# A change to a kernel

A Trainium2 kernel in raw Bass. Each change is traced through the code before it is run; then its result is given, and at the end why.

## The inputs

From the reference program:

~~~python
kernel_name = 'mk_adaln_ffn_d2_seqx_r8_ae1ce8'
~~~

The reference program's inputs, by name, type and shape:

~~~text
x: float32 [64, 32, 512]
cond_128: float32 [64, 128]
fside_S_0: float32 [32]
L0_cond_W0: float32 [128, 128]
L0_cond_b0: float32 [128]
L0_cond_W1: float32 [128, 128]
L0_cond_b1: float32 [128]
L0_cond_W2: float32 [128, 8]
L0_cond_b2: float32 [8]
L0_cond_weight: float32 [8, 32, 32, 1]
L0_cond_bias_k: float32 [8, 32]
L0_ffn_gate_q: int32 [1376, 512]
L0_ffn_gate_scale: float32 [1376]
L0_ffn_gate_A: float32 [512, 32]
L0_ffn_gate_B: float32 [32, 1376]
L0_ffn_up_q: int32 [1376, 512]
L0_ffn_up_scale: float32 [1376]
L0_ffn_up_A: float32 [512, 32]
L0_ffn_up_B: float32 [32, 1376]
L0_ffn_down_q: int32 [512, 1376]
L0_ffn_down_scale: float32 [512]
L0_ffn_down_A: float32 [1376, 32]
L0_ffn_down_B: float32 [32, 512]
L1_cond_weight: float32 [32, 8, 9]
L1_cond_c_weight: float32 [32, 128]
L1_ffn_weight: float32 [512, 512]
~~~

## The kernel

This version passes the check below. Parts that the changes do not touch are left out, as marked.

~~~python
from contextlib import ExitStack
from concourse import mybir
F32 = mybir.dt.float32
F32R = mybir.dt.float32r
BF16 = mybir.dt.bfloat16
I32 = mybir.dt.int32
ACT = mybir.ActivationFunctionType
ALU = mybir.AluOpType
AX_X = mybir.AxisListType.X
AX_XY = mybir.AxisListType.XY
P = 128
B, S, H = 64, 32, 512
TOKENS = B * S
I = 1376
R = 32
EXPERTS = 8
TAPS, PAD = 9, 4
CONV_GROUPS = 4
Q_ZERO, Q_STEP, LR_SCALE = 7.5, 0.005, 0.02
FP8_MAX, AMAX_MIN = 448.0, 1e-12
HC = H // P
HALF = H // 2
IC = -(-I // P)
GROUPS = TOKENS // P
GB = P // S
TILE = 512
TILES = TOKENS // TILE
TG = TILE // P
PHASES = 16
PLACES = H // PHASES
EDGE = 2 * PAD
CG = S // CONV_GROUPS
PAIRS = CONV_GROUPS // 2
STEPS = ((4, 6, 6),) + ((8, 8),) * (TILES - 2) + ((8, 6, 2),)
RING = 8
# ... lines 36 to 43 stand in the diff
LATE = GROUPS - TG
ACCUMULATED = (0, 1, 2, 3)
FUSED = (4, 5, 6, 8, 9, 12, 13)
# ... lines 47 to 55 left out
LAST_BANKS = (3, 5)
LAST_COLUMNS = TILE // 2
W_SPREAD = 5
# ... lines 59 to 71 stand in the diff
          lr_a, lr_b, down_q, down_s, down_a, down_b, conv_w, ctx_w, fside, ffn_w,
          batch_mask, ident_in, turned, edges, ffn_turned, bias_row, lr_b_rows, out):
    with ExitStack() as ctx:
        def sb(name, shape, dt, stack=ctx):
            return stack.enter_context(nc.sbuf_tensor(name, shape, dt))
        def sem(name):
            return ctx.enter_context(nc.semaphore(name))
        ps = ctx.enter_context(nc.psum_tensor("ps", [P, 8, 512], F32))
# ... lines 80 to 85 left out
        mix_kept = sb("mix_kept", [P, H], F32)
        diag = sb("diag", [P, P], F32)
        ident = sb("ident", [P, P], F32)
# ... lines 89 to 97 left out
        lr_a_w = sb("lr_a_w", [P, HC, 2, 2, R], F32R)
        down_sb = sb("down_sb", [P, H], F32)
        agg_b = sb("agg_b", [P, TOKENS], F32)
        mix = sb("mix", [P, GROUPS, P], F32)
# ... lines 102 to 106 left out
        s_sum = sb("s_sum", [P, 2, R], F32)
        ident_r = sb("ident_r", [P, P], F32R)
        t4d = sb("t4d", [P, TILE], F32R)
        phase1 = ExitStack()
        gate_w = sb("gate_w", [P, HC * I], F32R, phase1)
        up_w = sb("up_w", [P, HC * I], F32R, phase1)
        h_hi = sb("h_hi", [P, IC, TILE], F32R, phase1)
# ... lines 114 to 132 stand in the diff
        att_bias = sb("att_bias", [P, TILE // S, S], F32, early)
        pad_small = sb("pad_small", [P, SPARE], F32, early)
        stage_lr_a = sb("stage_lr_a", [P, HC, 2, R], F32, early)
# ... lines 136 to 142 stand in the diff
        lr_b_parts = sb("lr_b_parts", [P, 2, 2, LRC], F32R, early)
        warm_ones = sb("warm_ones", [P, TILE], BF16, early)
        pad_lr = sb("pad_lr", [P, 2 * I + H - 6 * LRC - TILE // 2], F32, early)
# ... lines 146 to 154 stand in the diff
        t16 = sb("t16", [P, TILES, PHASES, P], BF16, phase2)
        m16 = sb("m16", [P, 2, 2 * H], BF16, phase2)
        v_plus = sb("v_plus", [P, 2, 2 * H], F32, phase2)
# ... lines 158 to 160 left out
        def plain(ap):
            return ap.bitcast(F32)
# ... lines 163 to 201 left out
        logit_mm = sem("logit_mm")
        soft = sem("soft")
        exp_done = sem("exp_done")
# ... lines 205 to 212 stand in the diff
        aggb_mm, aggb_ready = sem("aggb_mm"), sem("aggb_ready")
        row_mm, row_ready, row_stored, row_in = sem("row_mm"), sem("row_ready"), sem("row_stored"), sem("row_in")
        ctx_mm, ctx_sum = sem("ctx_mm"), sem("ctx_sum")
# ... lines 216 to 218 left out
        lra_hi, lra_ready = sem("lra_hi"), sem("lra_ready")
# ... lines 220 to 328 left out
        def part_rows(p, m, v):
            return p[(2 * m + v) * R:(2 * m + v + 1) * R]
        def out_rows(g):
# ... lines 332 to 341 stand in the diff
            rows = x_nat[:, g, :].rearrange("p (k n) -> p k n", n=PLACES)
            engine.dma_start(turned[t].rearrange("p (k g n) -> p k g n", g=TG, n=PLACES)[:, :, gi, :],
                             rows).then_inc(done, 16)
            edge = edges[t].rearrange("p (k g n) -> p k g n", g=TG, n=PLACES)[:, :, gi, :]
            for at, into, of in ((0, 1, 0), (PAD, 0, 1)):
                engine.dma_start(edge[:, at:at + PAD, into:into + PLACES - 1],
                                 rows[:, at:at + PAD, of:of + PLACES - 1]).then_inc(done, 16)
        block = ctx.enter_context(nc.Block())
        @block.sync
        def _(sp):
            sp.dma_start(cond_in_sb[:], cond_pack).then_inc(cond_in, 16)
            sp.dma_start(cond_w_sb[:], cond_w).then_inc(mixw_in, 16)
            sp.dma_start(cond_w_left[:], cond_w_rest).then_inc(mixw_in, 16)
            sp.dma_start(ident[:], ident_in).then_inc(ident_loaded, 16)
            sp.dma_start(bias_k_sb[:], bias_k).then_inc(bias_k_in, 16)
            sp.dma_start(stage_lr_b[:].rearrange("p m n -> p (m n)"), lr_b).then_inc(lrb_in, 16)
            sp.dma_start(x_nat[:, 0:TG, :], x_tile(x, 0)).then_inc(x_in[0], 16)
            sp.dma_start(stage_lr_a[:].rearrange("p c m r -> p (c m r)"), lr_a).then_inc(lr_in, 16)
# ... lines 360 to 372 left out
            sp.dma_start(lr_b_rows.rearrange("m v r (c n) -> (r c) m v n", n=LRC),
                         plain(lr_b_parts[:])).then_inc(lrb_stored, 16)
# ... lines 375 to 393 left out
            for t in range(TILES):
                sp.dma_start(edges[t].rearrange("p (k q) -> p k q", q=P),
                             zeros[:].unsqueeze(1).to_broadcast([P, EDGE, P])).then_inc(edge_zero, 16)
# ... lines 397 to 416 left out
            for g in range(LATE):
                if g == LATE - 1:
                    sp.wait_ge(cond_mm, TILES * HC)
# ... lines 420 to 424 left out
            sp.wait_ge(wq_step, W_STEPS * HC)
# ... lines 426 to 447 left out
        def _(pe):
            mm = nc.tensor.matmul
            def keep_clock(n):
                for _ in range(n):
                    mm(ps[:, 7, :], warm_ones[:, 0:P], warm_ones[:], start=True, stop=True)
            pe.wait_ge(const_set, 2)
            keep_clock(WARM[0])
            pe.wait_ge(cond_in, 16)
            mm(ps[:, 0, 0:B], w0_sb, cond_sb, start=True, stop=True).then_inc(h0_mm, 1)
            keep_clock(WARM[1])
            pe.wait_ge(h0_act, 1)
            mm(ps[:, 1, 0:B], w1_sb, h0[:], start=True, stop=True).then_inc(h1_mm, 1)
            keep_clock(WARM[2])
            pe.wait_ge(h1_act, 1)
            mm(ps[0:B, 2, 0:EXPERTS], h1[:], w2_sb, start=True, stop=True).then_inc(logit_mm, 1)
# ... lines 463 to 478 stand in the diff
            def condition(t):
# ... lines 480 to 487 stand in the diff
                    last.then_inc(cond_mm, 1)
            def down_turn(t, j):
# ... lines 490 to 492 left out
                mm(ps[:, 5 + 2 * (j % 2), 0:P], s4[:, n % 2, :], ident_r[:], start=True, stop=True).then_inc(turn_mm, 1)
# ... lines 494 to 505 left out
            def down(t, j):
# ... lines 507 to 512 left out
                for ic in range(IC):
# ... lines 514 to 524 left out
                    for part in (h_hi, h_lo):
                        first, end = ic == 0 and part is h_hi, ic == IC - 1 and part is h_lo
                        for m in range(2):
                            last = mm(ps[:, 4 + 2 * (j % 2) + m, 0:HALF + R], part[0:k, ic, j * P:(j + 1) * P],
                                      down_w[0:k, ic, m, :], start=first, stop=end)
                last.then_inc(down_mm, 1)
# ... lines 531 to 533 left out
            def quantised_part(t, ic, m, c, part):
# ... lines 535 to 538 left out
                last = mm(ps[0:k, bank(ic, 2 * m), :], w[:, H * ic + c * k:H * ic + (c + 1) * k], part[:, c, :],
                          start=c == 0 and part is x1_hi, stop=c == HC - 1 and part is x1_lo)
                if c == HC - 1 and part is x1_lo:
                    last.then_inc(q_mm, 1)
# ... lines 543 to 551 left out
            def spread(col, to, mm_sem):
                mm(to, amax[:, col:col + 1].to_broadcast([P, P]), ident[:], start=True, stop=True).then_inc(mm_sem, 1)
            def convolve(n):
# ... lines 555 to 563 left out
                to = ps[:, n % CONV_BANKS, :]
                for c in range(CONV_GROUPS):
                    mm(to[:, c * P:(c + 1) * P], xt[n % XT][:, c, :], conv_wt[:, c, :], start=c == 0, stop=False)
                for r in range(PAIRS):
                    last = mm(to.rearrange("p (c q) -> p c q", q=P)[:, 2 * r:2 * r + 2, 0:EDGE * CG],
# ... lines 569 to 571 left out
                if n in BIAS_ON_PE:
                    last = mm(to.rearrange("p (c f o) -> p c f o", c=CONV_GROUPS, f=PHASES),
# ... lines 574 to 577 left out
                last.then_inc(conv_mm, 1)
            def convolve_last():
# ... lines 580 to 582 left out
                for r in range(PAIRS):
                    to = last_half(r)
                    mm(to.rearrange("p (c f o) -> p c f o", c=2, f=PHASES), ctx_pick[:],
                       ctx_rhs[:, n, r * 2 * CG:(r + 1) * 2 * CG].rearrange("p (c o) -> p c o", o=CG).unsqueeze(
                           2).to_broadcast([P, 2, PHASES, CG]), start=True, stop=False)
                    for c in range(2):
                        mm(to[:, c * P:(c + 1) * P], xt[n % XT][:, 2 * r + c, :], conv_wt[:, 2 * r + c, :],
                           start=False, stop=False)
# ... lines 591 to 597 stand in the diff
                pe.wait_ge(ctx_in, 3 * 16)
                for m in range(2):
                    last = mm(ps[m * B:(m + 1) * B, 3, 0:S], cond_sb, stage_ctx_w[:], start=True, stop=True)
                last.then_inc(ctx_mm, 1)
            for t in range(TILES):
                for c in range(HC):
                    pe.wait_ge(x1_hi_ready, t * HC + c + 1)
                    if t == 0:
                        quantised_part(0, 0, 0, c, x1_hi)
                        quantised_part(0, 0, 1, c, x1_hi)
                        if c == 0:
                            pe.wait_ge(lra_ready, 1)
                        low_rank_a(c, x1_hi)
                        quantised_part(0, 1, 0, c, x1_hi)
                    pe.wait_ge(x1_lo_ready, t * HC + c + 1)
                    if t > 0:
                        low_rank_a(c, x1_hi)
                    last = low_rank_a(c, x1_lo)
                    if c == HC - 1:
                        last.then_inc(p_mm, 1)
                    if t > 0 and c == HC - 1:
                        down_turn(t - 1, TG - 1)
                    if t == 0 and c == HC - 1:
                        mm(ps[0:B, FIRST_BANK[0], 0:S], att_t[:], bias_k_sb[:], start=True, stop=True).then_inc(row_mm, 1)
# ... lines 622 to 664 left out
                            pe.wait_ge(w_steps, 1)
                        pe.wait_ge((g_ready, u_ready)[m], t * IC + ic - 1)
                        low_rank(t, ic, m)
# ... lines 668 to 675 stand in the diff
                if n == 0:
                    down_turn(TILES - 1, TG - 1)
                if n == 1:
                    down_low_rank(TILES - 1, TG - 1)
            def keep_clock_late(n):
                for _ in range(n):
                    mm(ps[:, 7, :], t16[:, 0, 0, :], flat(t16[:, 0, 0:TG, :]), start=True, stop=True)
# ... lines 683 to 690 left out
            def add_input(g):
                if g >= 8:
                    wait_evicted(pe, g - 8)
                mm(ps[:, g % 8, :], diag[:], x_nat[:, g, :], start=True, stop=False).then_inc(add_mm, 1)
# ... lines 695 to 701 left out
            for n, (t, f0, k) in enumerate(steps):
# ... lines 703 to 709 left out
                for f in range(f0, f0 + k):
                    for gi in range(TG):
                        rows = slice(gi * PLACES, (gi + 1) * PLACES)
                        last = mm(ps[:, (t * TG + gi) % 8, :], q_fp8[rows, n % BUFS, (f - f0) * P:(f - f0 + 1) * P],
                                  ffn_rows[2 * f // PHASES][rows, f % (PHASES // 2), :],
                                  start=f == 0 and not fused(t * TG + gi), stop=f == PHASES - 1)
                        if f == f0 + k - 1:
                            last.then_inc(ffn_mm, 1)
# ... lines 718 to 720 left out
        def _(act):
            copy, activation = ACT.Copy, nc.scalar.activation
# ... lines 723 to 728 left out
            activation(h0[:], ps[:, 0, 0:B], ACT.Gelu, bias=b0_sb).then_inc(h0_act, 1)
            act.wait_ge(h1_mm, 1)
            activation(h1[:], ps[:, 1, 0:B], ACT.Gelu, bias=b1_sb).then_inc(h1_act, 1)
            load_table(1, ACT.Exp)
            act.wait_ge(soft, 2)
# ... lines 734 to 747 stand in the diff
            def split_mixed(t):
                for c in range(HC):
                    split_high(t, c)
            def swap_parts(t):
                act.wait_ge(p_mm, t + 1)
                for m in range(2):
                    for v in range(2):
# ... lines 755 to 773 stand in the diff
                activation(down_b4[:], stage_down_b[:], copy).then_inc(down_hi, 1)
                activation(ident_r[:], ident[:], copy)
            def repeated_high(t):
                for m, rows in enumerate(high_rows):
                    act.wait_ge(p_sum_ready, 2 * t + m + 1)
                    activation(t4[m][rows], p_sum[rows], copy).then_inc(t4_hi_ready, 1)
            def context_high():
                act.wait_ge(ctx_sum, 1)
                activation(ctx_parts[:], y_buf[:, 0, 0:S], copy).then_inc(ctx_hi, 1)
            def convolution_high():
                act.wait_ge(conv_in, 16)
                act.wait_ge(ctx_in, 3 * 16)
                activation(ctx_pick[:], stage_mask[:, GROUPS:], copy).then_inc(ctx_ready, 1)
# ... lines 787 to 793 left out
            def keep_turned(t, j):
                n = t * TG + j
                act.wait_ge(turn_mm, n + 1)
                activation(t4d[:, j * P:(j + 1) * P], ps[:, 5 + 2 * (j % 2), 0:P], copy).then_inc(t4d_ready, 1)
            def h_high(t, ic):
# ... lines 799 to 801 left out
                activation(h_hi[0:k, ic, :], a_buf[0:k, ic % 2, :], copy).then_inc(h_hi_ready, 1)
# ... lines 803 to 807 left out
            def conv_evict(n):
                act.wait_ge(conv_mm, n + 1)
                act.wait_ge(amax_ready, n + 1)
                activation(conv_columns(n), conv_bank(n), copy).then_inc(z_act, 1)
            def conv_evict_raw(n):
                act.wait_ge(conv_mm, n + 1)
                activation(conv_columns(n), conv_bank(n), copy).then_inc(z_raw, 1)
            def conv_evict_last():
                n = GROUPS - 1
                for r in range(PAIRS):
                    act.wait_ge(conv_half, r + 1)
                    act.wait_ge(amax_ready, n + r + 1)
                    last = activation(conv_columns(n)[:, :, 2 * r:2 * r + 2, :],
                                      last_half(r).rearrange("p (c f o) -> p f c o", c=2, f=PHASES), copy)
                last.then_inc(z_act, 1)
            def unit_diagonal():
                act.wait_ge(w_steps, 6)
                activation(diag[:], ident[:], copy, scale=w_unit_inv).then_inc(diag_unit, 1)
            for t in range(TILES):
# ... lines 827 to 832 left out
                for ic in range(IC):
# ... lines 834 to 845 left out
                    activation(b_buf[0:k, ic % 2, :], ps[0:k, bank(ic, 2), :], copy,
# ... lines 847 to 851 left out
                    if ic == 1 and t == 0:
                        context_high()
                    if ic == 3 and t == 0:
# ... lines 855 to 862 stand in the diff
                            act.wait_ge(w_steps, 6)
                        else:
                            act.wait_ge(wq_step, (c - 1) * W_STEPS + 1)
                        activation(w_abs16, ffn_f[:, c * H:(c + 1) * H], ACT.Abs,
# ... lines 867 to 873 stand in the diff
                    sum_high(t, j)
                    if j == 2 and t < TILES - 1:
# ... lines 876 to 914 left out
            activation(out_scale, x_max, copy, scale=w_unit).then_inc(out_scale_ready, 1)
# ... lines 916 to 918 left out
            for g in range(GROUPS):
# ... lines 920 to 923 left out
                if moved_by_act(g):
# ... lines 925 to 927 left out
                    activation(x_nat[:, g, :], ps[:, g % 8, :], copy, scale=out_scale).then_inc(o_act, 1)
            wait_evicted(act, LATE + 1)
# ... lines 930 to 940 stand in the diff
            nc.gpsimd.dma_start(bias_row, row_sb).then_inc(row_stored, 16)
            for t in range(TILES):
                for ic in range(IC):
                    n = t * IC + ic
                    k = width(ic)
                    if t > 0:
                        pool.wait_ge(h_hi_ready, n + 1)
                        nc.gpsimd.tensor_tensor(h_lo[0:k, ic, :], a_buf[0:k, ic % 2, :], plain(h_hi[0:k, ic, :]),
                                                ALU.subtract).then_inc(h_lo_ready, 1)
# ... lines 950 to 955 left out
                for j in range(TG if t + 1 < TILES else TG - 1):
                    n = t * TG + j
                    pool.wait_ge(y_ready, n + 1)
                    nc.gpsimd.tensor_tensor(x_nat[:, n, :], y_buf[:, j % 2, :], x_nat[:, n, :],
                                            ALU.add).then_inc(x2_ready, 1)
            pool.wait_ge(bias_kept, 1)
            for n in BIAS_BY_POOL:
                pool.wait_ge(z_raw, counted(n, BIAS_BY_POOL))
                nc.gpsimd.tensor_tensor(conv_columns(n), conv_columns(n), slot_bias(n), ALU.add).then_inc(z_pool, 1)
            pool.wait_ge(diag_unit, 1)
            pool.wait_ge(x_steps, 2)
            nc.gpsimd.tensor_scalar(diag[:], diag[:], x_inv, None, ALU.mult).then_inc(diag_ready, 1)
            pool.wait_ge(x2_out, len(ACCUMULATED) * 16)
            for g in ACCUMULATED:
                wait_evicted(pool, g)
                nc.gpsimd.dma_start(out_rows(g), x_nat[:, g, :], accum_op=ALU.add).then_inc(out_added, 16)
        @block.vector
        def _(dve):
            v = nc.vector
            v.memset(ones[:], 1.0).then_inc(const_set, 1)
            v.memset(minus_min, -ROUND_MIN)
            for floor in (X_MAX, W_ALL - 1):
                v.memset(amax[:, floor:floor + 1], AMAX_MIN).then_inc(floor_set, 1)
            v.memset(warm_ones[:], 1.0).then_inc(const_set, 1)
            dve.wait_ge(mixw_in, 2 * 16)
            v.tensor_copy(cond_w_hi[:], cond_w_sb[:]).then_inc(mixw_hi, 1)
            dve.wait_ge(cond_in, 16)
            dve.wait_ge(mixw_hi, 1)
            v.scalar_tensor_tensor(cond_w_parts[:].rearrange("k o p -> k (o p)"), plain(cond_w_hi[:]), w_sign,
                                   cond_w_left[:], ALU.mult, ALU.add).then_inc(mixw_ready, 1)
            dve.wait_ge(logit_mm, 1)
            v.tensor_tensor(logits[:], ps[0:B, 2, 0:EXPERTS], b2_sb, ALU.add).then_inc(soft, 1)
            dve.wait_ge(soft, 1)
            v.tensor_reduce(stat[:, 0:1], logits[:], AX_X, ALU.max, negate=True).then_inc(soft, 1)
# ... lines 990 to 1002 stand in the diff
            dve.wait_ge(att_bias_zero, 1)
# ... lines 1004 to 1015 stand in the diff
            def split_mixed(t):
                for c in range(HC):
                    dve.wait_ge(cond_mm, t * HC + c + 1)
# ... lines 1019 to 1024 stand in the diff
                split_low(t, HC - 1)
            def split_low(t, c):
                dve.wait_ge(x1_hi_ready, t * HC + c + 1)
                v.tensor_tensor(x1_lo[:, c, :], split_buf[c], plain(x1_hi[:, c, :]),
                                ALU.subtract).then_inc(x1_lo_ready, 1)
            def add_parts(t):
                for m, rows in enumerate(high_rows):
# ... lines 1032 to 1042 stand in the diff
            dve.wait_ge(row_mm, 1)
            v.tensor_copy(row_sb, ps[0:B, FIRST_BANK[0], 0:S]).then_inc(row_ready, 1)
            for n in range(4, EARLY):
                convert(n)
            dve.wait_ge(scale_in, 2 * 16)
            v.tensor_scalar(gate_sc[:], gate_sc[:], Q_STEP, None, ALU.mult).then_inc(scale_ready, 1)
            v.tensor_scalar(up_sc[:], up_sc[:], Q_STEP, None, ALU.mult).then_inc(scale_ready, 1)
            add_parts(0)
            def context_sum():
                dve.wait_ge(ctx_in, 3 * 16)
                dve.wait_ge(ctx_mm, 1)
                v.tensor_tensor(y_buf[:, 0, 0:S], ps[:, 3, 0:S], stage_side[:], ALU.add).then_inc(ctx_sum, 1)
            def context_full():
                dve.wait_ge(ctx_hi, 1)
                v.tensor_tensor(ctx_parts[B:P], y_buf[B:P, 0, 0:S], plain(ctx_parts[B:P]),
                                ALU.subtract).then_inc(ctx_low, 1)
                dve.wait_ge(ctx_low, 1)
                v.tensor_tensor(ctx_rhs[:], plain(ctx_parts[:]).unsqueeze(1).to_broadcast([P, GROUPS, S]),
                                stage_mask[:, 0:GROUPS].unsqueeze(2).to_broadcast([P, GROUPS, S]),
                                ALU.mult).then_inc(ctx_ready, 1)
# ... lines 1063 to 1067 left out
            def down_b_low():
                dve.wait_ge(down_hi, 2)
                rows = slice(2 * R, P)
                v.tensor_tensor(down_b4[rows, :], stage_down_b[rows, :], plain(down_b4[rows, :]),
                                ALU.subtract).then_inc(down_ready, 1)
            def down_scaled(t, j):
# ... lines 1074 to 1076 left out
                v.tensor_reduce(s_sum[:, n % 2, :], ps[:, x:x + 2, HALF:HALF + R].rearrange("p m r -> p r m"), AX_X,
                                ALU.add).then_inc(sum_ready, 1)
                if n >= 2:
                    dve.wait_ge(x2_ready, n - 1)
                v.tensor_tensor(y_buf[:, j % 2, :].rearrange("p (m n) -> p m n", m=2), ps[:, x:x + 2, 0:HALF],
                                down_sb[:].rearrange("p (m n) -> p m n", m=2), ALU.mult).then_inc(yq_ready, 1)
            def sum_low(t, j):
                n = t * TG + j
                dve.wait_ge(s4_hi_ready, n + 1)
                v.scalar_tensor_tensor(halves(s4, n)[:, 1], s_sum[:, n % 2, :].unsqueeze(1).to_broadcast([P, 2, R]),
                                       LR_SCALE, plain(halves(s4, n)[:, 0]), ALU.mult, ALU.subtract).then_inc(s4_ready, 1)
            def down_sum(t, j):
# ... lines 1089 to 1091 left out
                v.tensor_tensor(y_buf[:, j % 2, :], ps[:, 4 + 2 * (j % 2), :], y_buf[:, j % 2, :],
                                ALU.add).then_inc(y_ready, 1)
            def largest_of(row_mm, rows, at, largest, steps_done):
                dve.wait_ge(row_mm, rows)
                v.tensor_reduce(largest, ps[:, at, 0:rows * P], AX_X, ALU.max).then_inc(steps_done, 1)
# ... lines 1097 to 1104 left out
            def weight_largest():
                dve.wait_ge(wmax_part, HC)
                dve.wait_ge(floor_set, 2)
                v.tensor_reduce(amax[:, W_ALL:W_ALL + 1], amax[:, W_MAX:W_ALL], AX_X, ALU.max).then_inc(wmax, 1)
            def weight_scale():
                inverse_of(w_max, w_inv, w_steps)
                v.tensor_scalar(w_scale, w_inv, FP8_MAX, None, ALU.mult).then_inc(w_steps, 1)
# ... lines 1112 to 1242 left out
            def round_from(n, t, f0, k):
# ... lines 1244 to 1249 left out
                v.tensor_scalar(m16[:, n % 2, 0:k * P], flat(t16[:, t, f0:f0 + k, :]), x_round, ROUND_MIN,
                                ALU.mult, ALU.max).then_inc(m_ready, 1)
            def add_round(n, t, f0, k):
                if n in BY_ACT:
# ... lines 1254 to 1256 left out
                    v.scalar_tensor_tensor(v_plus[:, n % 2, 0:k * P], above[a % ACT_BUFS][:, 0:k * P], ROUND_MIN,
                                           scaled[a % ACT_BUFS][:, 0:k * P], ALU.add, ALU.add).then_inc(
# ... lines 1259 to 1263 left out
                v.scalar_tensor_tensor(v_plus[:, n % 2, 0:k * P], flat(t_t[:, t, f0:f0 + k, :]), x_scale,
                                       m16[:, n % 2, 0:k * P], ALU.mult, ALU.add).then_inc(v_plus_ready, 1)
            def subtract(n, t, f0, k):
# ... lines 1267 to 1270 left out
                if n in BY_ACT:
                    v.scalar_tensor_tensor(q, above[BY_ACT.index(n) % ACT_BUFS][:, 0:k * P], ROUND_MIN, v_sum,
                                           ALU.add, ALU.subtract).then_inc(q_fp8_ready, 1)
                else:
                    v.tensor_tensor(q, m16[:, n % 2, 0:k * P], v_sum, ALU.subtract).then_inc(q_fp8_ready, 1)
            def output(t):
                for g in range(t * TG, (t + 1) * TG):
                    if not moved_by_act(g):
                        dve.wait_ge(out_scale_ready, 1)
                        dve.wait_ge(ffn_mm, TG * last_step[t] + g % TG + 1)
                        v.scalar_tensor_tensor(x_nat[:, g, :], ps[:, g % 8, :], out_scale, x_nat[:, g, :],
                                               ALU.mult, ALU.add).then_inc(o_dve, 1)
# ... lines 1283 to 1294 left out
def kernel(x, cond_128, fside_S_0, L0_cond_W0, L0_cond_b0, L0_cond_W1, L0_cond_b1, L0_cond_W2, L0_cond_b2,
# ... lines 1296 to 1305 left out
    order, t_order = places[:, into_order].T.reshape(-1), places[:, of_order].T.reshape(-1)
    def chunked(w):
        w = a(w).T[order].reshape(HC, P, I)
        return np.concatenate([w[:, :, ic * P:ic * P + width(ic)].transpose(1, 0, 2).reshape(P, -1)
                               for ic in range(IC)], axis=1)
    def by_chunk(w):
        w = a(w)
        w = np.concatenate([w, np.zeros((IC * P - I,) + w.shape[1:], w.dtype)])
        return w.reshape(IC, P, -1).transpose(1, 0, 2).reshape(P, -1)
# ... lines 1315 to 1327 stand in the diff
    edge_w = np.zeros((2, CG, EDGE, PAIRS, 2, EDGE, CG), w.dtype)
    for m in range(CONV_GROUPS):
        same = slice(m * CG, (m + 1) * CG)
        for at, of in enumerate(of_order):
            for row, into in enumerate(into_order):
                if 0 <= into - of + PAD < TAPS:
                    conv_w[:, row, m, at] = w[same, :, into - of + PAD].T
                over = into - PHASES if row < PAD else into + PHASES
                if row < EDGE and 0 <= over - of + PAD < TAPS:
                    edge_w[m % 2, :, row, m // 2, m % 2, at] = w[same, :, over - of + PAD].T
    conv_w = np.concatenate([conv_w.reshape(P, CONV_GROUPS, P), edge_w.reshape(P, PAIRS, P)], axis=1)
    batch = np.arange(P)[:, None] % B
    batch_mask = np.concatenate([batch // (TG * GB) * GB + batch % GB == np.arange(GROUPS),
# ... lines 1341 to 1348 stand in the diff
        "lr_b": np.stack([a(w).reshape(P, LRC) for w in (L0_ffn_gate_B, L0_ffn_up_B)], axis=1).reshape(P, -1),
        "down_q": by_chunk(a(L0_ffn_down_q)[order].T), "down_s": broadcast(a(L0_ffn_down_scale)[order], P),
        "down_a": by_chunk(L0_ffn_down_A), "down_b": np.tile(a(L0_ffn_down_B)[:, order], (4, 1)),
        "conv_w": conv_w.reshape(P, -1), "ctx_w": a(L1_cond_c_weight).T,
        "fside": broadcast(fside_S_0, P),
        "ffn_w": a(L1_ffn_weight)[t_order][:, order].reshape(HC, P, H).transpose(1, 0, 2).reshape(P, -1),
        "batch_mask": batch_mask, "ident": np.eye(P, dtype=np.float32),
# ... lines 1356 to 1371 left out
~~~

## The check

Each version is built for the chip and then run in the instruction-level simulator with its race detector on. The run must end, and the outputs must be finite and agree with the reference within bounds. A version can fail by a data race, a semaphore race, a deadlock, NaN or inf, wrong values, a read of memory that it has not written, or a refusal by the build. The simulator fills memory that was never written with NaN and refuses most reads of bytes that still belong to an earlier tile. The race detector takes semaphore waits and drains, with what follows from them, as order. Queue order serves between TensorE's matmuls and transposes, except in the row-tile case below; on another engine it does not order a compute instruction's write after an earlier compute instruction's read, whatever the distance. It also counts as data races, when nothing orders them, two engines on one PSUM bank and 32-partition quadrant, reads included; two matmuls from different row tiles of one tiling mode into one bank and quadrant; and two Pool instructions in which different Q7 cores both read or both write the same 16 partitions, the cores being counted from each operand's start partition. A wait on an engine's compute instruction covers its earlier compute instructions. Most reads of SBUF or PSUM bytes last written under another tensor's name are refused, padding included.

## Change 1, to the kernel above

~~~diff
--- before.py
+++ after.py
@@ -36,8 +36,8 @@
 BUFS = 3
 WARM = (4, 2, 2, 6, 3)
 LRC = R * I // P
-MIX_BANK, BIAS_BANK = 5, 4
-FIRST_BANK = (6, 3, 7, MIX_BANK)
+TURN_BANK, BIAS_BANK = 6, 4
+FIRST_BANK = (6, 5, 7, 3)
 EARLY = 6
 XT = 12
 CONV_BANKS = 4
@@ -59,13 +59,14 @@
 W_EACH = 3
 W_STEPS = 4
 ROUND_SCALE, ROUND_MIN = 2.0 ** 20, 1.5 * 2.0 ** 14
-COND_WIDTHS = (B, P, P, EXPERTS, 1, 1, EXPERTS, 1, 1)
+COND_WIDTHS = (B, P, P, EXPERTS, 1, 1, EXPERTS, 1, 1, 1)
 PARTS = 4
 STACKED = PARTS * EXPERTS
 SPARE = 1856
 COND_AT = tuple(sum(COND_WIDTHS[:n]) for n in range(len(COND_WIDTHS)))
 COND_COLS = sum(COND_WIDTHS)
 OB = P // S
+OC = S // OB
 def width(ic):
     return min(P, I - ic * P)
 def build(nc, x, cond_pack, cond_w, cond_w_rest, bias_k, gate_q, up_q, gate_s, up_s,
@@ -114,19 +115,20 @@
         h_lo = sb("h_lo", [P, IC, TILE], F32R, phase1)
         phase1.close()
         early = ExitStack()
-        pad_gate = sb("pad_gate", [P, 2 * HC * I - 4 * (S // OB) * P], F32, early)
-        cond_w_sb = sb("cond_w_sb", [STACKED, S // OB * P], F32, early)
-        cond_w_left = sb("cond_w_left", [STACKED, S // OB * P], F32, early)
-        cond_w_hi = sb("cond_w_hi", [STACKED, S // OB * P], F32R, early)
-        cond_w_parts = sb("cond_w_parts", [STACKED, S // OB, P], F32R, early)
+        pad_gate = sb("pad_gate", [P, 2 * HC * I - 4 * OC * S], F32, early)
+        cond_w_sb = sb("cond_w_sb", [P, OC * S], F32, early)
+        cond_w_left = sb("cond_w_left", [P, OC * S], F32, early)
+        cond_w_hi = sb("cond_w_hi", [P, OC * S], F32R, early)
+        cond_w_parts = sb("cond_w_parts", [P, OC, S], F32R, early)
         cond_in_sb = sb("cond_in_sb", [P, COND_COLS], F32, early)
         h0 = sb("h0", [P, B], F32, early)
         h1 = sb("h1", [P, B], F32, early)
         logits = sb("logits", [B, EXPERTS], F32, early)
         probs = sb("probs", [B, EXPERTS], F32, early)
-        att = sb("att", [B, PARTS + PARTS // 2, EXPERTS], F32, early)
-        att_hi = sb("att_hi", [STACKED, B], F32R, early)
-        att_parts = sb("att_parts", [STACKED, B], F32R, early)
+        att = sb("att", [B, OB * PARTS, EXPERTS], F32, early)
+        att_hi = sb("att_hi", [P, B], F32R, early)
+        att_whole = sb("att_whole", [P, B], F32, early)
+        att_parts = sb("att_parts", [P, B], F32R, early)
         att_t = sb("att_t", [EXPERTS, B], F32, early)
         stat = sb("stat", [B, 6], F32, early)
         bias_k_sb = sb("bias_k_sb", [EXPERTS, S], F32, early)
@@ -136,7 +138,7 @@
         stage_mask = sb("stage_mask", [P, GROUPS + P], F32, early)
         stage_side = sb("stage_side", [P, S], F32, early)
         stage_ctx_w = sb("stage_ctx_w", [P, S], F32, early)
-        used = 4 * (COND_COLS + 2 * B + (2 + PARTS * 3 // 2) * EXPERTS + 3 * B + 6 + S + TILE + SPARE + HC * 2 * R
+        used = 4 * (COND_COLS + 2 * B + (2 + OB * PARTS) * EXPERTS + 4 * B + 6 + S + TILE + SPARE + HC * 2 * R
                     + GROUPS + P + S + S)
         pad_h = sb("pad_h", [P, (4 * IC * TILE - used) // 4 + 32], F32, early)
         stage_lr_b = sb("stage_lr_b", [P, 2, LRC], F32, early)
@@ -146,9 +148,9 @@
         stage_down_b = sb("stage_down_b", [P, H], F32, early)
         stage_down_a = sb("stage_down_a", [P, IC, R], F32, early)
         early.close()
-        cond_sb, w0_sb, w1_sb, w2_sb, b0_sb, b1_sb, b2_sb, w_sign, att_sign = (
+        cond_sb, w0_sb, w1_sb, w2_sb, b0_sb, b1_sb, b2_sb, w_sign, att_sign, att_kept = (
             cond_in_sb[0:rows, COND_AT[n]:COND_AT[n] + COND_WIDTHS[n]]
-            for n, rows in enumerate((P, P, P, P, P, P, B, STACKED, STACKED)))
+            for n, rows in enumerate((P, P, P, P, P, P, B, P, P, P)))
         phase2 = ExitStack()
         t_t = sb("t_t", [P, TILES, PHASES, P], F32, phase2)
         xt_own = sb("xt_own", [P, 2 * HC * I - HC * TOKENS], F32, phase2)
@@ -205,8 +207,9 @@
         att_tr = sem("att_tr")
         att_ready = sem("att_ready")
         mix_mm = sem("mix_mm")
-        mix_ready, mix_saved, mix_rest = sem("mix_ready"), sem("mix_saved"), sem("mix_rest")
-        att_hi_ready, att_parts_ready, att_zero = sem("att_hi_ready"), sem("att_parts_ready"), sem("att_zero")
+        mix_ready, mix_rest = sem("mix_ready"), sem("mix_rest")
+        att_whole_ready = sem("att_whole_ready")
+        att_hi_ready, att_parts_ready = sem("att_hi_ready"), sem("att_parts_ready")
         att_bias_zero = sem("att_bias_zero")
         mixw_hi, mixw_ready = sem("mixw_hi"), sem("mixw_ready")
         bias_k_in, ident_loaded = sem("bias_k_in"), sem("ident_loaded")
@@ -332,10 +335,9 @@
             return out[g * P:(g + 1) * P, :]
         def x_tile(dram, t):
             return dram[t * TILE:(t + 1) * TILE, :].rearrange("(g p) h -> p g h", p=P)
-        def mix_cells(src, q, b, g0, g1):
-            cells = src[q * S:(q + 1) * S, :].rearrange("p (o g b) -> p b g o", g=GROUPS, b=GB)[:, b, g0:g1]
-            blocks = mix[b * S:(b + 1) * S, g0:g1, b * S:(b + 1) * S].rearrange("p g (o q) -> p q g o", q=OB)[:, q]
-            return blocks, cells
+        def mix_cells(b, g0, g1):
+            cells = ps[b * S:(b + 1) * S, 0:OB, :].rearrange("p r (o g b) -> p b g o r", g=GROUPS, b=GB)[:, b, g0:g1]
+            return mix[b * S:(b + 1) * S, g0:g1, b * S:(b + 1) * S].rearrange("p g (o r) -> p g o r", r=OB), cells
         row_sb = y_buf[0:B, 0, P:P + S]
         def store(engine, g, done):
             t, gi = divmod(g, TG)
@@ -463,16 +465,19 @@
             keep_clock(WARM[3])
             pe.wait_ge(soft, 4)
             pe.wait_ge(ident_loaded, 16)
-            pe.wait_ge(att_zero, 1)
-            for at, to in ((PARTS // 2, 3), (0, 2)):
-                nc.tensor.transpose(ps[0:STACKED, to, 0:B], att[:, at:at + PARTS, :].rearrange("b n k -> b (n k)"),
-                                    ident[0:B, 0:B]).then_inc(att_tr, 1)
+            nc.tensor.transpose(ps[:, TURN_BANK, 0:B], att[:].rearrange("b n k -> b (n k)"),
+                                ident[0:B, 0:B]).then_inc(att_tr, 1)
             keep_clock(WARM[4])
             pe.wait_ge(att_parts_ready, 1)
             pe.wait_ge(mixw_ready, 1)
-            for o in range(S // OB):
-                last = mm(ps[:, MIX_BANK, o * B:(o + 1) * B], cond_w_parts[:, o, :], att_parts[:], start=True, stop=True)
-            last.then_inc(mix_mm, 1)
+            for o in range(OC):
+                for r in range(OB):
+                    rows = slice(r * STACKED, (r + 1) * STACKED)
+                    last = mm(ps[:, r, o * B:(o + 1) * B],
+                              cond_w_parts[rows, o, :].unsqueeze(1).to_broadcast([STACKED, GB, S]),
+                              att_parts[rows, :], start=True, stop=True)
+                    if o == OC - 1:
+                        last.then_inc(mix_mm, 1)
             pe.wait_ge(att_ready, 2)
             mm(ps[:, BIAS_BANK, :], ones[:], att_bias[:].rearrange("k b s -> k (b s)"),
                start=True, stop=True).then_inc(aggb_mm, 1)
@@ -480,8 +485,8 @@
                 pe.wait_ge(x_in[t], 16)
                 for c in range(HC):
                     to = FIRST_BANK[c] if t == 0 else c
-                    if to == MIX_BANK:
-                        pe.wait_ge(mix_saved, 1)
+                    if t == 0 and to == BIAS_BANK - 1:
+                        pe.wait_ge(mix_rest, GB)
                     for g in range(t * TG, (t + 1) * TG):
                         last = mm(ps[:, to, (g % TG) * P:(g % TG + 1) * P], x_nat[:, g, c * P:(c + 1) * P],
                                   mix[:, g, :], start=True, stop=True)
@@ -591,7 +596,6 @@
                     mm(to.rearrange("p (c q) -> p c q", q=P)[:, :, 0:EDGE * CG], xt[n % XT][:, CONV_GROUPS + r, :],
                        conv_wt[:, CONV_GROUPS + r, :].rearrange("p (c q) -> p c q", c=2), start=False,
                        stop=True).then_inc(conv_half, 1)
-            keep_clock(4)
             pe.wait_ge(mix_ready, 2)
             condition(0)
             def context():
@@ -668,8 +672,6 @@
                 for j in range(TG):
                     down(t, j)
                     if t + 1 < TILES and j == TG - 2:
-                        if t == 0:
-                            pe.wait_ge(mix_rest, OB * GB)
                         condition(t + 1)
             for n in range(GROUPS - 1):
                 convolve(n)
@@ -734,14 +736,15 @@
             activation(probs[:], logits[:], ACT.Exp, bias=stat[:, 0:1], accum_out=stat[:, 1:2]).then_inc(exp_done, 1)
             act.wait_ge(lrb_in, 16)
             activation(lr_b_parts[:, :, 0, :], stage_lr_b[:], copy).then_inc(lrb_hi, 1)
-            act.wait_ge(att_tr, 2)
-            activation(att_hi[:], ps[0:STACKED, 3, 0:B], copy).then_inc(att_hi_ready, 1)
-            act.wait_ge(mix_mm, 1)
+            act.wait_ge(att_tr, 1)
+            activation(att_hi[:], ps[:, TURN_BANK, 0:B], copy).then_inc(att_hi_ready, 1)
+            act.wait_ge(mix_mm, OB)
             act.wait_ge(mix_zero, 1)
-            for q in range(2, OB):
-                for b in range(GB):
-                    last = activation(*mix_cells(ps[:, MIX_BANK, :], q, b, 0, TG), copy)
+            for b in range(2, GB):
+                last = activation(*mix_cells(b, 0, TG), copy)
             last.then_inc(mix_ready, 1)
+            def spread_rest(b):
+                activation(*mix_cells(b, TG, GROUPS), copy).then_inc(mix_rest, 1)
             def split_high(t, c):
                 act.wait_ge(xs_ready, t * HC + c + 1)
                 activation(x1_hi[:, c, :], split_buf[c], copy).then_inc(x1_hi_ready, 1)
@@ -755,19 +758,15 @@
                         last = activation(part_rows(p_swap, m, v), part_rows(ps[:, bank(0, 1), :], m, 1 - v), copy,
                                           scale=LR_SCALE)
                     last.then_inc(p_swapped, 1)
+            spread_rest(2)
+            act.wait_ge(aggb_mm, 1)
+            activation(agg_b[:, 0:TILE], ps[:, BIAS_BANK, :], copy).then_inc(aggb_ready, 1)
+            spread_rest(3)
             act.wait_ge(lr_in, 16)
             activation(lr_a_w[:, :, :, 0, :], stage_lr_a[:], copy).then_inc(lra_hi, 1)
-            act.wait_ge(aggb_mm, 1)
-            activation(agg_b[:, 0:TILE], ps[:, BIAS_BANK, :], copy).then_inc(aggb_ready, 1)
-            act.wait_ge(mix_ready, 2)
-            activation(mix_kept[:], ps[:, MIX_BANK, :], copy).then_inc(mix_saved, 1)
             split_mixed(0)
             load_table(2, ACT.Silu)
             swap_parts(0)
-            def spread_rest(q):
-                act.wait_ge(mix_saved, 1)
-                for b in range(GB):
-                    activation(*mix_cells(mix_kept[:], q, b, TG, GROUPS), copy).then_inc(mix_rest, 1)
             def down_weights_high():
                 act.wait_ge(down_in, 3 * 16)
                 activation(down_w[:, :, 0, HALF:], stage_down_a[:], copy).then_inc(down_hi, 1)
@@ -855,8 +854,6 @@
                         convolution_high()
                     act.wait_ge(g_ready, n + 1)
                     activation(a_buf[0:k, ic % 2, :], a_buf[0:k, ic % 2, :], ACT.Silu).then_inc(silu_ready, 1)
-                    if t == 0 and 4 <= ic < 4 + OB:
-                        spread_rest(ic - 4)
                     if t == TILES - 1 and W_SPREAD <= ic < W_SPREAD + HC:
                         c = ic - W_SPREAD
                         if c == 0:
@@ -867,7 +864,6 @@
                                    scale=w_round).then_inc(w_abs, 1)
                 h_high(t, IC - 1)
                 if t == TILES - 1:
-                    act.wait_ge(mix_rest, OB * GB)
                     act.wait_ge(bias_mm, 1)
                     activation(conv_bias[:], ps[:, 3, :], copy).then_inc(bias_kept, 1)
                 for j in range(TG - 1):
@@ -930,11 +926,11 @@
             act.dma_start(out_rows(LATE + 1), x_nat[:, LATE + 1, :]).then_inc(out_done, 16)
         @block.gpsimd
         def _(pool):
-            nc.gpsimd.memset(att[:, 0:PARTS // 2, :], 0.0).then_inc(att_zero, 1)
             nc.gpsimd.memset(mix[:], 0.0).then_inc(mix_zero, 1)
             nc.gpsimd.memset(att_bias[:], 0.0).then_inc(att_bias_zero, 1)
             nc.gpsimd.memset(zeros[:], 0.0).then_inc(zero_set, 1)
             pool.wait_ge(lrb_hi, 1)
+            pool.wait_ge(att_ready, 2)
             nc.gpsimd.tensor_tensor(lr_b_parts[:, :, 1, :], stage_lr_b[:], plain(lr_b_parts[:, :, 0, :]),
                                     ALU.subtract).then_inc(lrb_ready, 1)
             pool.wait_ge(row_ready, 1)
@@ -990,13 +986,15 @@
             dve.wait_ge(exp_done, 1)
             v.reciprocal(stat[:, 2:3], stat[:, 1:2]).then_inc(soft, 1)
             dve.wait_ge(soft, 3)
-            v.tensor_scalar(att[:, PARTS // 2:, :], probs[:].unsqueeze(1).to_broadcast([B, PARTS, EXPERTS]),
+            v.tensor_scalar(att[:], probs[:].unsqueeze(1).to_broadcast([B, OB * PARTS, EXPERTS]),
                             stat[:, 2:3], None, ALU.mult).then_inc(soft, 1)
-            dve.wait_ge(att_tr, 2)
+            dve.wait_ge(att_tr, 1)
+            v.tensor_scalar(att_whole[:], ps[:, TURN_BANK, 0:B], att_kept, None, ALU.mult).then_inc(att_whole_ready, 1)
             dve.wait_ge(att_hi_ready, 1)
-            v.scalar_tensor_tensor(att_parts[:], plain(att_hi[:]), att_sign, ps[0:STACKED, 2, 0:B], ALU.mult,
+            dve.wait_ge(att_whole_ready, 1)
+            v.scalar_tensor_tensor(att_parts[:], plain(att_hi[:]), att_sign, att_whole[:], ALU.mult,
                                    ALU.add).then_inc(att_parts_ready, 1)
-            v.tensor_copy(att_t[:], ps[0:EXPERTS, 3, 0:B]).then_inc(att_ready, 1)
+            v.tensor_copy(att_t[:], ps[0:EXPERTS, TURN_BANK, 0:B]).then_inc(att_ready, 1)
             dve.wait_ge(att_ready, 1)
             dve.wait_ge(bias_k_in, 16)
             first = TILE // S
@@ -1004,12 +1002,13 @@
             v.tensor_tensor(att_bias[0:EXPERTS], att_t[:, 0:first].unsqueeze(2).to_broadcast([EXPERTS, first, S]),
                             bias_k_sb[:].unsqueeze(1).to_broadcast([EXPERTS, first, S]),
                             ALU.mult).then_inc(att_ready, 1)
-            dve.wait_ge(mix_mm, 1)
+            dve.wait_ge(mix_mm, OB)
             dve.wait_ge(mix_zero, 1)
-            for q in range(2):
-                for b in range(GB):
-                    last = v.tensor_copy(*mix_cells(ps[:, MIX_BANK, :], q, b, 0, TG))
+            for b in range(2):
+                last = v.tensor_copy(*mix_cells(b, 0, TG))
             last.then_inc(mix_ready, 1)
+            for b in range(2):
+                v.tensor_copy(*mix_cells(b, TG, GROUPS)).then_inc(mix_rest, 1)
             def convert(n):
                 dve.wait_ge(q_in[n % RING], 16 * (n // RING + 1))
                 v.tensor_scalar(slot_weights(n), slot_values(n), Q_ZERO, None, ALU.subtract).then_inc(q_ready, 1)
@@ -1019,6 +1018,12 @@
                     v.tensor_tensor(split_buf[c], ps[:, FIRST_BANK[c] if t == 0 else c, :], agg_b[:, t * TILE:(t + 1) * TILE],
                                     ALU.add).then_inc(xs_ready, 1)
                     if c == 0 and t == 0:
+                        convert(0)
+                        convert(1)
+                        dve.wait_ge(lra_hi, 1)
+                        v.tensor_tensor(lr_a_w[:, :, :, 1, :], stage_lr_a[:], plain(lr_a_w[:, :, :, 0, :]),
+                                        ALU.subtract).then_inc(lra_ready, 1)
+                    if c == 1 and t == 0:
                         convert(2)
                     if c > 0:
                         split_low(t, c - 1)
@@ -1032,11 +1037,6 @@
                     dve.wait_ge(p_swapped, 2 * t + m + 1)
                     v.scalar_tensor_tensor(p_sum[rows], ps[rows, bank(0, 1), :], LR_SCALE, p_swap[rows], ALU.mult,
                                            ALU.add).then_inc(p_sum_ready, 1)
-            convert(0)
-            convert(1)
-            dve.wait_ge(lra_hi, 1)
-            v.tensor_tensor(lr_a_w[:, :, :, 1, :], stage_lr_a[:], plain(lr_a_w[:, :, :, 0, :]),
-                            ALU.subtract).then_inc(lra_ready, 1)
             dve.wait_ge(aggb_ready, 1)
             split_mixed(0)
             convert(3)
@@ -1315,13 +1315,13 @@
     def broadcast(w, n):
         return np.broadcast_to(a(w)[None, :], (n, len(w)))
     def in_parts(values):
-        return np.repeat(np.array(values, np.float32), EXPERTS)[:, None]
-    cond_w = a(L0_cond_weight).reshape(EXPERTS, S * S)
+        return np.tile(np.repeat(np.array(values, np.float32), EXPERTS), OB)[:, None]
+    cond_w = a(L0_cond_weight).reshape(EXPERTS, OC, OB, S).transpose(2, 0, 1, 3).reshape(OB, EXPERTS, OC * S)
     lr_a = np.stack([a(L0_ffn_gate_A)[order], a(L0_ffn_up_A)[order]], axis=1).reshape(HC, P, 2 * R).transpose(1, 0, 2)
     cond_pack = np.zeros((P, COND_COLS), np.float32)
     for at, w in zip(COND_AT, (a(cond_128).T, a(L0_cond_W0), a(L0_cond_W1), a(L0_cond_W2), a(L0_cond_b0)[:, None],
                                a(L0_cond_b1)[:, None], broadcast(L0_cond_b2, B), in_parts((1, -1, 1, -1)),
-                               in_parts((1, 1, -1, -1)))):
+                               in_parts((1, 1, -1, -1)), in_parts((0, 0, 1, 1)))):
         cond_pack[:w.shape[0], at:at + w.shape[1]] = w
     w = a(L1_cond_weight)
     conv_w = np.zeros((CG, PHASES, CONV_GROUPS, PHASES, CG), w.dtype)
@@ -1341,8 +1341,9 @@
                                  batch // GB % TG == np.arange(P) // PLACES], axis=1).astype(np.float32)
     arrays = {
         "x": a(x).reshape(TOKENS, H)[:, order], "cond_pack": cond_pack,
-        "cond_w": np.concatenate([cond_w] * PARTS),
-        "cond_w_rest": np.concatenate([np.zeros_like(cond_w), cond_w] * (PARTS // 2)), "bias_k": a(L0_cond_bias_k),
+        "cond_w": np.stack([cond_w] * PARTS, axis=1).reshape(P, -1),
+        "cond_w_rest": np.stack([np.zeros_like(cond_w), cond_w] * (PARTS // 2), axis=1).reshape(P, -1),
+        "bias_k": a(L0_cond_bias_k),
         "gate_q": chunked(L0_ffn_gate_q), "up_q": chunked(L0_ffn_up_q),
         "gate_s": by_chunk(L0_ffn_gate_scale), "up_s": by_chunk(L0_ffn_up_scale),
         "lr_a": lr_a.reshape(P, -1),
~~~

### Trace

1. The diff in order.
 - Constants: `MIX_BANK` goes, `TURN_BANK` is 6, `FIRST_BANK` becomes (6, 5, 7, 3); `COND_WIDTHS` gains one column; `OC` = 8.
 - SBUF: the cond_w buffers become [128, 256], `att` [64, 16, 8], `att_hi` and `att_parts` [128, 64], new `att_whole` [128, 64]; both pads follow.
 - `att_kept` is a new view of the packed inputs.
 - Semaphores: `mix_saved` and `att_zero` go, `att_whole_ready` comes.
 - `mix_cells` reads PSUM banks 0..3 in partitions b*32..b*32+31.
 - PE: one transpose into bank 6, then 32 matmuls of K=32 into banks 0..3, with four `mix_mm` increments; `condition` waits on `mix_rest` before bank 3; `keep_clock(4)` and the late wait go.
 - ACT: one read of bank 6, mix copies for b = 2, 3, `spread_rest` moved forward, `mix_kept` copy removed.
 - Pool: one memset removed, a wait on `att_ready` added.
 - DVE: `att` scaled in one write, new `att_whole` operation, mix copies for b = 0, 1, converts and the low part of lr_a moved into `split_mixed`.
 - Host: cond_w and sign columns rearranged.

2. Sizes. The four cond_w buffers use 4*8*32 = 1024 words, which is what `pad_gate` subtracts; before it was 4*8*128 = 4096. In `used`, logits, probs and att give (2+16)*8, and att_hi, att_whole, att_parts, att_t give 4*B. Both agree with the tiles. The width tuple and the rows tuple each have ten entries. This is consistent.

3. Are all bytes of `att` written before the transpose? The DVE `tensor_scalar` writes all of `att[:]` and increments `soft` to 4; PE waits `soft, 4`. The removed memset covered rows that no longer exist. The transpose has 64 input partitions, 128 output partitions and 64 columns, and `ident[0:B, 0:B]` is covered by `ident_loaded`. This closes.

4. Values of the parts. Partition r*32 + part*8 + e. att: kept (0,0,1,1), sign (1,1,-1,-1) gives hi, hi, whole-hi, whole-hi. Weights: sign (1,-1,1,-1) with left (0,w,0,w) gives hi, w-hi, hi, w-hi. Their sum is (hi+lo)(hi+lo). The host stacks PARTS on axis 1 after OB, which gives the same partition order, and `in_parts` tiles its 32 values four times to 128. `reshape(EXPERTS, OC, OB, S)` maps second index o*4+r, and `mix_cells` writes to "(o r)". The output partition is b*32+s through the broadcast stationary operand, and column o*64 + g*4 + b is selected by b. The values agree.

5. Do the K=32 matmuls from different row tiles share a bank? Row tile r goes only to `ps[:, r, ...]`: r=0 to bank 0, r=1 to bank 1, r=3 to bank 3. At o=0 the columns are 0..63, at o=4 256..319, at o=7 448..511. No bank receives two row tiles. Former users of banks 0, 1, 2 (h0, h1, logits) were read before `soft` reached 4, and PE waited for that. The last trip of each r increments `mix_mm`, so both readers wait for 4.

6. Do the mix copies collide? DVE takes b=0, 1, partitions 0..63; ACT takes b=2, 3, partitions 64..127. The quadrants are disjoint, also for the rest copies. The Trainium skill's PSUM page allows different quadrants of one bank at once. `mix` itself was zeroed by Pool and both engines wait `mix_zero`. Closed.

7. Can PE overwrite banks 0..3 while they are read? `condition(0)` with c=0,1,2 writes 6, 5, 7. At c=3, `to` is 3 = `BIAS_BANK - 1`, and PE waits `mix_rest, 4`: two from DVE, two from ACT. Later users of banks 0..2 stand behind this wait in PE's queue. `condition(1)` reads mix for groups 4..7, also covered. ACT can reach `spread_rest(3)`, since its `aggb_mm` comes from an earlier PE matmul that needs only `att_ready` 2. No cycle exists here.

8. Does moving the lr_a work stall anything? DVE at c=0 adds, increments `xs_ready`, then waits `lra_hi`; ACT raises it before `split_mixed(0)`. PE waits `lra_ready` after `x1_hi_ready` 1, which ACT can produce from `xs_ready` 1. No cycle. Pool's wait for `att_ready, 2` depends on DVE work that needs `att_bias_zero`, which Pool increments earlier. No cycle.

9. Bank 6 after the transpose has three reads. ACT: `act.wait_ge(att_tr, 1)` then `activation(att_hi[:], ps[:, TURN_BANK, 0:B], copy).then_inc(att_hi_ready, 1)`. DVE: `dve.wait_ge(att_tr, 1)` then `v.tensor_scalar(att_whole[:], ps[:, TURN_BANK, 0:B], att_kept, ...)`, then `dve.wait_ge(att_hi_ready, 1)`, and later `att_t` from `ps[0:EXPERTS, TURN_BANK, 0:B]`. The third is ordered after the ACT read by `att_hi_ready`. Is the `att_whole` read ordered with the ACT read?

10. DVE's wait on `att_hi_ready` stands after the `att_whole` instruction, so it cannot delay it. ACT waits `lrb_in`, `att_tr`; nothing on ACT before `att_hi` waits `att_whole_ready`. The only shared event is `att_tr` reaching 1, which releases both. Both instructions read bank 6, partitions 0..127, so all four quadrants overlap. The old code waited `att_hi_ready` before its first PSUM read on DVE and used banks 2 and 3 besides. The Trainium skill's PSUM page states that ScalarE read against VectorE read on one bank and quadrant collides, and the check counts reads included. The question ends in an unordered pair.

11. Does the next write of bank 6 have an order? `condition(0)` c=0 follows `mix_ready` 2, whose increments come after these reads on both engines. That pair is closed, so only the reader pair remains.

12. Forecast: operands look legal, the values agree and no deadlock shows. The one fault is the pair of reads of bank 6 by ACT and DVE released by the same `att_tr` increment. It is present in every schedule as a missing order, so the race detector should report a PSUM bank conflict early in the kernel.

Verdict before the run: it fails with a data race (chance of passing: 4 in 100).

### Result

The version was refused by the build.

~~~text
AssertionError: matmul: the stationary operand (lhsT) lowers to [[256, 32], [0, 4], [1, 32]], which must be a [K, M] pattern with exactly one free dimension (got 3 dims including the partition dim); slice or rearrange lhsT so its free dims merge (the compiler back end: "RHS AP can only have one free dimension")
  line 1368, in kernel: build(nc, *aps, turned, edges, ffn_turned, bias_row, lr_b_rows, out)
  line 449, in build: @block.tensor
  line 476, in _: last = mm(ps[:, r, o * B:(o + 1) * B],
~~~

## Trying a fix

The message refuses the stationary operand `[[256, 32], [0, 4], [1, 32]]`: 32 partitions, `GB` = 4 copies at step 0, then `S` = 32 elements. Steps 0 and 1 cannot merge, while a stationary operand may have one free dimension. Change 1 set this off with `.unsqueeze(1).to_broadcast([STACKED, GB, S])`; step 4 of the trace took that operand as given.

A repair must supply 128 contiguous weights per `o`. Four DVE writes fill `cond_w_parts` [128, 8, 128], keeping the 32 matmuls; `pad_gate` then subtracts 3*256 + 1024 = 1792 words. Other printed stationary operands show no such repeated pair.

The refusal also hid the unordered reads of bank 6 named in step 10, so DVE's wait on `att_hi_ready` moves before its `att_whole` read.

~~~diff
--- before.py
+++ after.py
@@ -116,9 +116,9 @@
         phase1.close()
         early = ExitStack()
-        pad_gate = sb("pad_gate", [P, 2 * HC * I - 4 * OC * S], F32, early)
+        pad_gate = sb("pad_gate", [P, 2 * HC * I - 3 * OC * S - OC * P], F32, early)
         cond_w_sb = sb("cond_w_sb", [P, OC * S], F32, early)
         cond_w_left = sb("cond_w_left", [P, OC * S], F32, early)
         cond_w_hi = sb("cond_w_hi", [P, OC * S], F32R, early)
-        cond_w_parts = sb("cond_w_parts", [P, OC, S], F32R, early)
+        cond_w_parts = sb("cond_w_parts", [P, OC, P], F32R, early)
         cond_in_sb = sb("cond_in_sb", [P, COND_COLS], F32, early)
         h0 = sb("h0", [P, B], F32, early)
@@ -475,5 +475,5 @@
                     rows = slice(r * STACKED, (r + 1) * STACKED)
                     last = mm(ps[:, r, o * B:(o + 1) * B],
-                              cond_w_parts[rows, o, :].unsqueeze(1).to_broadcast([STACKED, GB, S]),
+                              cond_w_parts[rows, o, :],
                               att_parts[rows, :], start=True, stop=True)
                     if o == OC - 1:
@@ -978,6 +978,9 @@
             dve.wait_ge(cond_in, 16)
             dve.wait_ge(mixw_hi, 1)
-            v.scalar_tensor_tensor(cond_w_parts[:].rearrange("k o p -> k (o p)"), plain(cond_w_hi[:]), w_sign,
-                                   cond_w_left[:], ALU.mult, ALU.add).then_inc(mixw_ready, 1)
+            for b in range(GB):
+                last = v.scalar_tensor_tensor(cond_w_parts[:, :, b * S:(b + 1) * S],
+                                              plain(cond_w_hi[:]).rearrange("k (o s) -> k o s", s=S), w_sign,
+                                              cond_w_left[:].rearrange("k (o s) -> k o s", s=S), ALU.mult, ALU.add)
+            last.then_inc(mixw_ready, 1)
             dve.wait_ge(logit_mm, 1)
             v.tensor_tensor(logits[:], ps[0:B, 2, 0:EXPERTS], b2_sb, ALU.add).then_inc(soft, 1)
@@ -990,6 +993,6 @@
                             stat[:, 2:3], None, ALU.mult).then_inc(soft, 1)
             dve.wait_ge(att_tr, 1)
+            dve.wait_ge(att_hi_ready, 1)
             v.tensor_scalar(att_whole[:], ps[:, TURN_BANK, 0:B], att_kept, None, ALU.mult).then_inc(att_whole_ready, 1)
-            dve.wait_ge(att_hi_ready, 1)
             dve.wait_ge(att_whole_ready, 1)
             v.scalar_tensor_tensor(att_parts[:], plain(att_hi[:]), att_sign, att_whole[:], ALU.mult,
~~~

Each stationary slice becomes 128 consecutive elements, with the same value at b*32+s for every b. `mixw_ready` stays at one increment, on the last of the four writes, which covers the others. The space total is unchanged, and 1792 words stay below the earlier 4096. The moved wait orders both bank 6 readers and adds no cycle. The remaining risk is a left-out user of the moved banks or a rule for float32r row tiles; a pass is more likely than not. Chance of passing: 70 in 100.

The patched version passed the check.

The pass confirms that `cond_w_parts` with 128 stored weights per `o` is accepted and gives the right values; the patched version was not run on a chip. The patch cures the refusal. No run tested the moved `att_hi_ready` wait alone, so its need rests on the code. The patch also takes 768 words from `pad_gate`. The sentence before the run that a repair "must supply 128 contiguous weights per `o`" is stricter than the message, which asks for one free dimension only: `amax[:, col:col+1].to_broadcast([P, P])` in `spread` is a stationary operand whose single free dimension has step 0. Separate matmuls with 32 weights for each b would also have one free dimension; that form was not run.

## Why change 1 failed

The rule comes from the message: a stationary operand is a `[K, M]` pattern with exactly one free dimension, and the builder asserts it at the matmul, before any simulation. A repeat with step 0 cannot merge with a run of consecutive elements. Before change 1 these lines were protected by contiguous columns: `cond_w_parts[:, o, :]` was a run of 128.

On a chip. The build refuses this version, so no program exists and nothing reaches a chip.

The trace in hindsight. Step 4 went wrong. It said "The output partition is b*32+s through the broadcast stationary operand" and checked the values only, assuming that the builder takes such an operand. Step 12 repeated this as "operands look legal". The printed passing lines put `to_broadcast` with a surviving inner dimension on moving operands, as in the `ctx_rhs` call, so they were no evidence for a stationary one.

Steps 9 and 10 named a second fault, the ACT and DVE reads of `TURN_BANK` both released by `att_tr`. The printed lines support that reading, but no run showed it: the build stopped first, and the patched version already orders the two reads by `att_hi_ready`. Step 12 was also wrong to call the pair of reads "The one fault" and to forecast a race report, since the build refusal is met before any race.

Step 3 gave a false reason when it said that the removed memset "covered rows that no longer exist": `att[:, 0:PARTS // 2, :]` still exists in the larger tile, and the memset is not needed because the DVE `tensor_scalar` now writes all of `att[:]`. Its conclusion stands.

To carry over. When a change gives a matmul a broadcast or rearranged stationary operand, write out its [step, count] list and check that everything after the partition entry merges into one free dimension, before tracing values or races.
